# A change to a kernel

A Trainium2 kernel in Tile for eight cores. Each change is traced through the code before it is run; then its result is given, and at the end why.

## The inputs

From the reference program:

~~~python
kernel_name = 'mk_xattn_ffn_d1_seqx_r8_72af74'
~~~

The reference program's inputs, by name, type and shape, before any split over the cores:

~~~text
x: bfloat16 [4, 512, 128]
ctx_1024: bfloat16 [4, 77, 128]
L0_xattn_Wq: bfloat16 [128, 128]
L0_xattn_Wk: bfloat16 [128, 128]
L0_xattn_Wv: bfloat16 [128, 128]
L0_xattn_gru_wih: bfloat16 [384, 128]
L0_xattn_gru_whh: bfloat16 [384, 128]
L0_xattn_gru_bih: bfloat16 [384]
L0_xattn_gru_bhh: bfloat16 [384]
L0_xattn_slot_norm_w: bfloat16 [128]
L0_xattn_input_norm_w: bfloat16 [128]
L0_ffn_Wg: bfloat16 [128, 8]
L0_ffn_Wu: bfloat16 [8, 128, 256]
L0_ffn_Wd: bfloat16 [8, 256, 128]
L0_ffn_W1: bfloat16 [128, 256]
L0_ffn_W2: bfloat16 [256, 128]
~~~

## The kernel

This version passes the check below.

~~~python
import concourse.bass as bass
import concourse.tile as tile
from concourse import mybir
from concourse.libnrt import (
    PhysicalAddress,
    get_dma_mask_from_physical,
    logical_to_physical_core_id,
)
from concourse.masks import make_identity
F32 = mybir.dt.float32
BF = mybir.dt.bfloat16
ALU = mybir.AluOpType
ACTF = mybir.ActivationFunctionType
AX = mybir.AxisListType
ENG = mybir.EngineType
P = 128
D = 128
M = 77
H = 256
E = 8
SCALE = D ** -0.5
EPS_HI, EPS_LO = 9.98377799987793e-07, 1.622538547962904e-09
LN_SCALE = -0.5 * 4.852030263919617
LN_SET = "natural_log_exp_and_others"
TANH_SET = "exp_and_others"
GELU_SET = "gelu_and_others"
def input_shard_spec():
    return {
        "x": (("core_a", "core_b"), "hbm", None),
        "ctx_1024": (("core_a", "core_b"), None, None),
    }
def route(arm, rank, n, skew=False):
    base = arm.logical - arm.logical % 8
    dst = logical_to_physical_core_id(base + rank, arm.node_id_4, trn_type="TRN2")
    mask = get_dma_mask_from_physical(int(arm) % 128, dst)
    got = [e for e in range(16) if mask >> e & 1]
    got = got[-n:] if skew else got[:n]
    assert len(got) == n
    return PhysicalAddress.from_phys(dst).pnc, sum(1 << e for e in got)
def kernel(tc: tile.TileContext, ins: dict, outs: list) -> None:
    nc = tc.nc
    ins = {k: v[:] for k, v in ins.items()}
    x = ins["x"]
    ctx = ins["ctx_1024"]
    out = outs[0][:]
    V, S, G, T = nc.vector, nc.scalar, nc.gpsimd, nc.tensor
    from contextlib import ExitStack
    es = ExitStack()
    with es:
        es.enter_context(tc.manual_schedule(engines={ENG.PE, ENG.Activation, ENG.DVE, ENG.SP}))
        cst = es.enter_context(tc.sbuf_pool(name="cst", bufs=1))
        wk = es.enter_context(tc.sbuf_pool(name="wk", bufs=2))
        xt = cst.tile([P, 2, D], BF, name="xt")
        ctx_sb = cst.tile([M, D], BF, name="ctx_sb")
        wk_ = cst.tile([P, D], BF, name="wk_")
        wq_ = cst.tile([P, D], BF, name="wq_")
        wv_ = cst.tile([P, D], BF, name="wv_")
        wih = cst.tile([P, 3, D], BF, name="wih")
        whh = cst.tile([P, 3, D], BF, name="whh")
        brow = cst.tile([2, 3, D], BF, name="brow")
        bhn = cst.tile([P, 1], BF, name="bhn")
        wn0 = cst.tile([P, 1], BF, name="wn0")
        wn1 = cst.tile([P, 1], BF, name="wn1")
        wg = cst.tile([P, E], BF, name="wg")
        wu = cst.tile([P, E + 1, 2 * D], BF, name="wu")
        wd = cst.tile([P, E + 1, 2, D], BF, name="wd")
        nc.sync.dma_start(out=xt[:], in_=x[0].rearrange("(t p) d -> p t d", t=2))
        S.dma_start(out=wq_[:], in_=ins["L0_xattn_Wq"])
        nc.sync.dma_start(out=wk_[:], in_=ins["L0_xattn_Wk"])
        nc.sync.dma_start(out=wn1[:], in_=ins["L0_xattn_input_norm_w"].rearrange("(d o) -> d o", o=1))
        S.dma_start(out=ctx_sb[:], in_=ctx[0])
        nc.sync.dma_start(out=wn0[:], in_=ins["L0_xattn_slot_norm_w"].rearrange("(d o) -> d o", o=1))
        nc.sync.dma_start(out=wih[:], in_=ins["L0_xattn_gru_wih"].rearrange("(c p) d -> p c d", p=P))
        nc.sync.dma_start(out=wv_[:], in_=ins["L0_xattn_Wv"])
        nc.sync.dma_start(out=whh[:], in_=ins["L0_xattn_gru_whh"].rearrange("(c p) d -> p c d", p=P))
        nc.sync.dma_start(out=brow[0:1], in_=ins["L0_xattn_gru_bih"].rearrange("(o c d) -> o c d", o=1, c=3))
        nc.sync.dma_start(out=brow[1:2], in_=ins["L0_xattn_gru_bhh"].rearrange("(o c d) -> o c d", o=1, c=3))
        nc.sync.dma_start(out=bhn[:], in_=ins["L0_xattn_gru_bhh"][2 * D : 3 * D].rearrange("(d o) -> d o", o=1))
        nc.sync.dma_start(out=wg[:], in_=ins["L0_ffn_Wg"])
        def load_ffn():
            V.memset(wu[:, 0, 0:2], 0.0)
            nc.sync.dma_start(out=wu[:, 0:E], in_=ins["L0_ffn_Wu"].rearrange("e d f -> d e f"))
            nc.sync.dma_start(out=wu[:, E], in_=ins["L0_ffn_W1"])
            nc.sync.dma_start(out=wd[:, 0:E], in_=ins["L0_ffn_Wd"].rearrange("e (p c) d -> p e c d", c=2))
            nc.sync.dma_start(out=wd[:, E], in_=ins["L0_ffn_W2"].rearrange("(p c) d -> p c d", c=2))
        S.preload_act_table_set(LN_SET)
        idb = cst.tile([P, P], BF, name="idb")
        make_identity(nc, idb[:])
        every = cst.tile([64, 8, 2, 2, D], BF, name="every")
        ones = cst.tile([P, P], BF, name="ones")
        V.memset(ones[:], 1.0)
        rcv = cst.tile([M, 6], F32, name="rcv")
        V.memset(rcv[:], 0.0)
        e1 = cst.tile([P, 2], F32, name="e1")
        V.memset(e1[:, 0:1], 1e-11)
        V.memset(e1[:, 1:2], 1e-5)
        eps6 = cst.tile([P, 1], F32, name="eps6")
        V.memset(eps6[:], 1e-6)
        lns = cst.tile([M, 1], F32, name="lns")
        V.memset(lns[:], LN_SCALE)
        invd = cst.tile([P, P], BF, name="invd")
        V.memset(invd[:], 1.0 / D)
        half = cst.tile([2, H], BF, name="half")
        V.memset(half[:], 0.5)
        onr = cst.tile([2, H], BF, name="onr")
        V.memset(onr[:], 1.0)
        cmat = cst.tile([P, P], BF, name="cmat")
        nhalf = cst.tile([P, 2], F32, name="nhalf")
        V.memset(nhalf[:], -0.5)
        epsr = cst.tile([1, P], F32, name="epsr")
        V.memset(epsr[:], 1.0)
        epl = cst.tile([2, M], BF, name="epl")
        V.memset(epl[:], EPS_LO)
        V.memset(epl[0:1], EPS_HI)
        eps2 = cst.tile([1, 2], F32, name="eps2")
        V.memset(eps2[:], 1e-6)
        snd = cst.tile([M, 6], F32, name="snd")
        G.tensor_copy(every[0:1, 0, 0, 0, 0:1], idb[0:1, 0:1])
        G.memset(every[:].rearrange("q r t u d -> q (r t u d)").bitcast(F32), 0.0)
        cc = es.enter_context(
            tc.collective(replica_groups=[list(range(8))], shared_outs=[rcv[:], every[:]], sems=8)
        )
        def swap(k):
            n = 2
            for arm in tc.SwitchCoreId([ENG.Pool], n=512):
                pnc, mask = route(arm, (arm.logical % 8) ^ 1, n)
                cc.remote_dma(
                    rcv[:, k : k + 1], snd[:, k : k + 1], remote_sem=cc.sems[k],
                    pid=pnc, routing_id=arm.pa.rid, dma_engine_mask=mask,
                )
            cc.wait_inc(cc.sems[k], n, acquire=[rcv[:, k : k + 1]])
        gmat = cst.tile([P, M], BF, name="gmat")
        vw = cst.tile([M, 3 * D], BF, name="vw")
        whT = cst.tile([P, 3, D], BF, name="whT")
        wiT = cst.tile([P, 3, D], BF, name="wiT")
        bm = cst.tile([P, 3 * D], BF, name="bm")
        h16 = cst.tile([P, H], BF, name="h16")
        hhf = cst.tile([P, H], BF, name="hhf")
        xT = cst.tile([P, H], BF, name="xT")
        zh = cst.tile([P, H], BF, name="zh")
        p16 = cst.tile([P, H], BF, name="p16")
        rsc = cst.tile([M, 1], F32, name="rsc")
        rss = cst.tile([M, 1], F32, name="rss")
        ctxs = cst.tile([M, D], BF, name="ctxs")
        ctxT2 = cst.tile([P, M], BF, name="ctxT2")
        wgf = cst.tile([P, E], F32, name="wgf")
        bhh_n = cst.tile([P, 1], F32, name="bhh_n")
        sl = [slice(t * P, (t + 1) * P) for t in range(2)]
        def reorder(dst, src):
            V.tensor_copy(
                dst[:].rearrange("p (t u q) -> p t u q", t=2, u=2),
                src[:].rearrange("p (t q u) -> p t u q", t=2, u=2),
            )
        ps1_cm = tc.psum_pool(name="ps1", bufs=1)
        ps1 = ps1_cm.__enter__()
        def bank(tag, shape, dt=F32):
            return ps1.tile(shape, dt, name="ps_" + tag, tag=tag)
        wide = ones[:].rearrange("p (o d) -> p o d", o=1).broadcast_to([P, 4, P])
        def warm(n):
            for _ in range(n):
                T.matmul(idle[:], ones[:], wide, start=True, stop=True)
        idle = bank("c", [P, 4, P])
        warm(6)
        ap = bank("r1", [P, D])
        T.matmul(ap[:], wk_[:], wq_[:], start=True, stop=True)
        st = cst.tile([P, 2, 6], F32, name="st")
        ag = cst.tile([P, 2, 2], F32, name="ag")
        for t in range(2):
            V.bn_stats(st[:, t], xt[:, t])
        for t in range(2):
            V.bn_aggr(ag[:, t], st[:, t])
        lva = cst.tile([P, 2, 2], F32, name="lva")
        vr = cst.tile([P, 2, 2], F32, name="vr")
        S.activation(lva[:, 0], ag[:, :, 1], ACTF.Ln, scale=1.0 + 1e-6, bias=e1[:, 0:1])
        S.activation(vr[:, 0], lva[:, 0], ACTF.Exp, scale=-0.5)
        aT = cst.tile([P, D], BF, name="aT")
        V.tensor_copy(aT[:], ap[:])
        wn1f = cst.tile([P, 1], F32, name="wn1f")
        V.tensor_copy(wn1f[:], wn1[:])
        ctp = bank("r0", [P, M], BF)
        T.transpose(ctp[:], ctx_sb[:], idb[0:M, 0:M])
        warm(1)
        ctxT = cst.tile([P, M], BF, name="ctxT")
        S.activation(ctxT[:], ctp[:], ACTF.Copy, scale=wn1f[:])
        gp = bank("x0", [P, M])
        T.matmul(gp[:], aT[:], ctxT[:], start=True, stop=True)
        sn = cst.tile([P, 2, D], BF, name="sn")
        snT = cst.tile([P, H], BF, name="snT")
        snp = bank("x1", [P, H], BF)
        for t in range(2):
            V.tensor_scalar(sn[:, t], xt[:, t], ag[:, t, 0:1], vr[:, 0, t : t + 1], ALU.subtract, ALU.mult)
            T.transpose(snp[:, sl[t]], sn[:, t], idb[:])
        warm(1)
        V.tensor_scalar(gmat[:], gp[:], wn0[:], None, ALU.mult)
        reorder(snT, snp)
        wTp = bank("z", [P, 3, D], BF)
        for c in range(3):
            T.transpose(wTp[:, c], wih[:, c], idb[:])
        sraw = bank("s", [M, H])
        T.matmul(sraw[:], gmat[:], snT[:], start=True, stop=True)
        warm(1)
        h0 = cst.tile([P, 2, D], BF, name="h0")
        hp = bank("b", [P, H], BF)
        junk = wk.tile([M, D], F32, name="junk")
        cms = wk.tile([M, 1], F32, name="cms")
        lrc = wk.tile([M, 1], F32, name="lrc")
        S.activation(lva[:, 1], ag[:, :, 1], ACTF.Ln, bias=e1[:, 1:2])
        S.activation(vr[:, 1], lva[:, 1], ACTF.Exp, scale=-0.5)
        S.activation(junk[:], ctx_sb[:], ACTF.Square, accum_out=cms[:])
        S.activation(lrc[:], cms[:], ACTF.Ln, scale=1.0 / D, bias=eps6[0:M])
        S.activation(rss[:], lrc[:], ACTF.Exp, scale=-0.5, bias=lns[:])
        S.activation(wiT[:, 0:2], wTp[:, 0:2], ACTF.Copy, scale=0.5)
        S.copy(wiT[:, 2], wTp[:, 2])
        S.activation(rsc[:], lrc[:], ACTF.Exp, scale=-0.5)
        for t in range(2):
            V.tensor_scalar(h0[:, t], xt[:, t], ag[:, t, 0:1], vr[:, 1, t : t + 1], ALU.subtract, ALU.mult)
        bp = bank("r1", [P, 3 * D])
        T.matmul(bp[:], wv_[:], wiT[:].rearrange("p c d -> p (c d)"), start=True, stop=True)
        S.copy(bm[:], bp[:])
        for it in range(3):
            last = it == 2
            km, kz = 2 * it, 2 * it + 1
            nmx = snd[:, km : km + 1]
            zz = snd[:, kz : kz + 1]
            ee = wk.tile([M, H], BF, name="ee")
            if it == 0:
                nm0 = wk.tile([M, 1], F32, name="nm0")
                V.tensor_reduce(nm0[:], sraw[:], AX.X, ALU.max, negate=True)
                V.tensor_scalar(nmx, nm0[:], rss[:], None, ALU.mult)
                S.activation(ee[:], sraw[:], ACTF.Exp, bias=nmx, scale=rss[:], accum_out=zz)
            else:
                lms = wk.tile([M, H], F32, name="lms")
                rsb = wk.tile([M, H], F32, name="rsb")
                S.activation(lms[:], msb[:], ACTF.Ln)
                S.activation(rsb[:], lms[:], ACTF.Exp, scale=-0.5)
                ssn = wk.tile([M, H], F32, name="ssn")
                mx = wk.tile([M, 1], F32, name="mx")
                V.tensor_tensor_reduce(ssn[:], sraw[:], rsb[:], 1.0, -3.0e38, ALU.mult, ALU.max, mx[:])
                V.tensor_scalar(nmx, mx[:], -1.0, None, ALU.mult)
                S.activation(ee[:], ssn[:], ACTF.Exp, bias=nmx, accum_out=zz)
            swap(km)
            if it == 0:
                for t in range(2):
                    T.transpose(hp[:, sl[t]], h0[:, t], idb[:])
                wTp2 = bank("x0", [P, 3, D], BF)
                for c in range(3):
                    T.transpose(wTp2[:, c], whh[:, c], idb[:])
                vp = bank("r0", [M, 3 * D])
                T.matmul(vp[:], ctxT[:], bm[:], start=True, stop=True)
                reorder(h16, hp)
                V.tensor_scalar(whT[:], wTp2[:], 0.5, None, ALU.mult)
                V.tensor_scalar(bhh_n[:], bhn[:], 0.5, None, ALU.mult)
                S.activation(vw[:], vp[:], ACTF.Copy, scale=rsc[:])
                V.tensor_scalar(ctxs[:], ctx_sb[:], rss[:], None, ALU.mult)
            zhp = bank("z", [P, 2, H])
            zp, hnp = zhp[:, 0], zhp[:, 1]
            T.matmul(hnp, whT[:, 2], h16[:], start=True, stop=True)
            T.matmul(zp, brow[:, 1], half[:], start=True, stop=True, skip_group_check=True)
            T.matmul(zp, whT[:, 1], h16[:], start=False, stop=True, skip_group_check=True)
            if it == 0:
                ctp2 = bank("b", [P, M], BF)
                T.transpose(ctp2[:], ctxs[:], idb[0:M, 0:M])
            if it == 1:
                xp = bank("b", [P, H], BF)
                for t in range(2):
                    T.transpose(xp[:, sl[t]], xt[:, t], idb[:])
            xps = [bank("x0", [P, P]), bank("x1", [P, P])]
            for t in range(2):
                T.matmul(xps[t][:], brow[0:1, 2], onr[0:1, 0:P], start=True, stop=True)
            rps = [bank("r0", [P, P])]
            T.matmul(rps[0][:], brow[:, 0], half[:, 0:P], start=True, stop=False)
            T.matmul(rps[0][:], whT[:, 0], h16[:, sl[0]], start=False, stop=True)
            dm = wk.tile([M, 1], F32, name="dm")
            ff = wk.tile([M, 1], F32, name="ff")
            V.tensor_scalar(dm[:], nmx, rcv[:, km : km + 1], 80.0, ALU.subtract, ALU.min)
            S.activation(ff[:], dm[:], ACTF.Exp)
            swap(kz)
            V.tensor_scalar(hhf[:], h16[:], 0.5, None, ALU.mult)
            hns = wk.tile([P, H], F32, name="hns")
            V.tensor_scalar(hns[:], hnp, bhh_n[:], None, ALU.add)
            if it == 0:
                V.tensor_scalar(ctxT2[:], ctp2[:], wn1f[:], None, ALU.mult)
            if it == 1:
                reorder(xT, xp)
            S.preload_act_table_set(TANH_SET)
            rps.append(bank("r1", [P, P]))
            T.matmul(rps[1][:], brow[:, 0], half[:, 0:P], start=True, stop=False)
            T.matmul(rps[1][:], whT[:, 0], h16[:, sl[1]], start=False, stop=True)
            warm(1 if it == 0 else 4)
            if it == 0:
                load_ffn()
            zt = wk.tile([M, 1], F32, name="zt")
            V.scalar_tensor_tensor(zt[:], rcv[:, kz : kz + 1], ff[:], zz, ALU.mult, ALU.add)
            w16 = wk.tile([M, 1], BF, name="w16")
            with nc.allow_low_precision(reason="matmul operand"):
                V.reciprocal(w16[:], zt[:])
            rpb = bank("b", [P, 2 * P])
            rp = rpb[:, 0:2]
            T.matmul(rp, epsr[:], eps2[:], start=True, stop=True)
            for t in range(2):
                T.matmul(rp[:, t : t + 1], ee[:, sl[t]], w16[:], start=False, stop=True, skip_group_check=True)
            warm(2)
            vwz = wk.tile([M, 3 * D], BF, name="vwz")
            V.tensor_scalar(vwz[:], vw[:], w16[:], None, ALU.mult)
            rr = wk.tile([P, 2], BF, name="rr")
            with nc.allow_low_precision(reason="matmul operand"):
                V.reciprocal(rr[:], rp)
            rrb = [rpb[0:M, P : 2 * P], bank("s", [M, P])[:]]
            for t in range(2):
                T.matmul(rrb[t], rr[:, t : t + 1].broadcast_to([P, M]), idb[:], start=True, stop=True, skip_group_check=True)
            warm(1)
            pp = wk.tile([M, H], BF, name="pp")
            tr = wk.tile([P, H], F32, name="tr")
            t1 = wk.tile([P, H], BF, name="t1")
            nn = wk.tile([P, H], BF, name="nn")
            tz = wk.tile([P, H], BF, name="tz")
            for t in range(2):
                V.tensor_tensor(pp[:, sl[t]], ee[:, sl[t]], rrb[t], ALU.mult)
                T.matmul(rps[t][:], vwz[:, 0:D], pp[:, sl[t]], start=False, stop=True, skip_group_check=True)
                T.matmul(xps[t][:], vwz[:, 2 * D : 3 * D], pp[:, sl[t]], start=False, stop=True, skip_group_check=True)
            T.matmul(zp, vwz[:, D : 2 * D], pp[:], start=False, stop=True, skip_group_check=True)
            if last:
                warm(1)
            else:
                msb = bank("b", [M, H])
                T.matmul(msb[:], epl[:], onr[:], start=True, stop=True, skip_group_check=True)
            for t in range(2):
                S.activation(tr[:, sl[t]], rps[t][:], ACTF.Tanh)
                V.scalar_tensor_tensor(t1[:, sl[t]], tr[:, sl[t]], 1.0, hns[:, sl[t]], ALU.add, ALU.mult)
                T.matmul(xps[t][:], idb[:], t1[:, sl[t]], start=False, stop=True, skip_group_check=True)
            if it == 0:
                gp2 = bank("r0", [P, M])
                T.matmul(gp2[:], aT[:], ctxT2[:], start=True, stop=True)
            warm(2 if last else 4)
            S.activation(tz[:], zp, ACTF.Tanh)
            for t in range(2):
                S.activation(nn[:, sl[t]], xps[t][:], ACTF.Tanh)
            zc = wk.tile([P, H], BF, name="zc")
            V.tensor_scalar(zc[:], tz[:], -0.5, 0.5, ALU.mult, ALU.add)
            V.scalar_tensor_tensor(zh[:], tz[:], 1.0, hhf[:], ALU.add, ALU.mult)
            if not last:
                S.preload_act_table_set(LN_SET)
                sq = wk.tile([P, H], BF, name="sq")
                sraw = bank("s", [M, H])
                V.tensor_tensor(p16[:, sl[0]], nn[:, sl[0]], zc[:, sl[0]], ALU.mult)
                V.tensor_tensor(p16[:, sl[1]], nn[:, sl[1]], zc[:, sl[1]], ALU.mult)
                for t in range(2):
                    V.tensor_tensor(h16[:, sl[t]], p16[:, sl[t]], zh[:, sl[t]], ALU.add)
                for t in range(2):
                    V.tensor_tensor(sq[:, sl[t]], h16[:, sl[t]], h16[:, sl[t]], ALU.mult)
                    T.matmul(msb[:, sl[t]], invd[:, 0:M], sq[:, sl[t]], start=False, stop=True, skip_group_check=True)
                if it == 0:
                    V.tensor_scalar(gmat[:], gp2[:], wn0[:], None, ALU.mult)
                T.matmul(sraw[:], gmat[:], h16[:], start=True, stop=True)
                if it == 0:
                    V.tensor_scalar(cmat[:], idb[:], 1.0 / D, None, ALU.subtract)
                    V.tensor_copy(wgf[:], wg[:])
        y16 = cst.tile([P, 2, D], BF, name="y16")
        xh16 = cst.tile([P, H], BF, name="xh16")
        x2f = cst.tile([P, H], F32, name="x2f")
        sq2 = cst.tile([P, H], BF, name="sq2")
        vs2 = cst.tile([P, 2], F32, name="vs2")
        rs2 = cst.tile([P, 2], F32, name="rs2")
        rs16 = cst.tile([P, 2], BF, name="rs16")
        cw = cst.tile([P, 2, E], F32, name="cw")
        x2c = [bank("r0", [P, P]), bank("r1", [P, P])]
        for t in range(2):
            T.matmul(x2c[t][:], cmat[:], xT[:, sl[t]], start=True, stop=False)
            T.matmul(x2c[t][:], cmat[:], zh[:, sl[t]], start=False, stop=False)
        for t in range(2):
            V.tensor_tensor(p16[:, sl[t]], nn[:, sl[t]], zc[:, sl[t]], ALU.mult)
            T.matmul(x2c[t][:], cmat[:], p16[:, sl[t]], start=False, stop=True)
        warm(2)
        vv = [bank("s", [P, 1]), bank("z", [P, 1])]
        for t in range(2):
            S.activation(sq2[:, sl[t]], x2c[t][:], ACTF.Square)
            T.matmul(vv[t][:], sq2[:, sl[t]], invd[:, 0:1], start=True, stop=True)
        S.preload_act_table_set(GELU_SET)
        V.tensor_copy(x2f[:, sl[0]], x2c[0][:])
        for t in range(2):
            V.tensor_scalar(vs2[:, t : t + 1], vv[t][:], 1e-5, None, ALU.add)
            G.tensor_tensor(rs2[:, t : t + 1], vs2[:, t : t + 1], nhalf[:, 0:1], ALU.pow)
            if t == 0:
                V.tensor_copy(x2f[:, sl[1]], x2c[1][:])
        lg = [bank("b", [P, E]), bank("z", [P, E])]
        m8 = cst.tile([P, 2, 8], F32, name="m8")
        ms = cst.tile([P, 2], F32, name="ms")
        nb = cst.tile([P, 2], F32, name="nb")
        th = cst.tile([P, 2, E], F32, name="th")
        mk = cst.tile([P, 2, E], F32, name="mk")
        rb2 = [bank("x0", [P, P]), bank("x1", [P, P])]
        T.matmul(lg[0][:], x2f[:, sl[0]], wgf[:], start=True, stop=True)
        warm(1)
        T.matmul(lg[1][:], x2f[:, sl[1]], wgf[:], start=True, stop=True)
        warm(1)
        def top2(t):
            V.max(m8[:, t], lg[t][:])
            V.tensor_scalar(ms[:, t : t + 1], m8[:, t, 0:1], m8[:, t, 1:2], -0.5, ALU.add, ALU.mult)
        def scale(t):
            V.tensor_copy(rs16[:, t : t + 1], rs2[:, t : t + 1])
            T.matmul(rb2[t][:], rs16[:, t : t + 1].broadcast_to([P, P]), idb[:], start=True, stop=True)
        def bias(t):
            V.tensor_tensor(nb[:, t : t + 1], ms[:, t : t + 1], rs2[:, t : t + 1], ALU.mult)
        def norm(t):
            V.tensor_tensor(xh16[:, sl[t]], x2f[:, sl[t]], rb2[t][:], ALU.mult)
        def gate(t, src):
            S.activation(th[:, t], src, ACTF.Tanh, bias=nb[:, t : t + 1], scale=rs2[:, t : t + 1])
        def mask(t, src):
            V.tensor_scalar(mk[:, t], src, m8[:, t, 1:2], 0.5, ALU.is_ge, ALU.mult)
        def weigh(t):
            V.scalar_tensor_tensor(cw[:, t], th[:, t], 1.0, mk[:, t], ALU.add, ALU.mult)
        top2(0)
        scale(0)
        bias(0)
        gate(0, lg[0][:])
        top2(1)
        scale(1)
        norm(0)
        bias(1)
        gate(1, lg[1][:])
        norm(1)
        hl = cst.tile([P, H], BF, name="hl")
        res = cst.tile([P, H], BF, name="res")
        V.tensor_tensor(hl[:], p16[:], zh[:], ALU.add)
        V.tensor_tensor(res[:], hl[:], xT[:], ALU.add)
        for t in range(2):
            mask(t, lg[t][:])
        ps1_cm.__exit__(None, None, None)
        groups = [
            [(0, E)], [(0, 0), (0, 1)], [(0, 2), (0, 3)], [(0, 4), (0, 5)], [(0, 6), (0, 7)],
            [(1, E), (1, 0)], [(1, 1), (1, 2)], [(1, 3), (1, 4)], [(1, 5), (1, 6)], [(1, 7)],
        ]
        with (
            tc.psum_pool(name="ps4", bufs=3, reuse_waits="tile") as ps4,
            tc.psum_pool(name="ps5", bufs=5, reuse_waits="tile") as ps5,
        ):
            accs = [[None, None], [None, None]]
            pairs = ((0, 0), (0, 2))
            extra = [None]
            ges = {}
            def up(g):
                n = len(groups[g])
                hp = ps4.tile([P, 4, P], F32, name="hpre")
                for i, (t, e) in enumerate(groups[g]):
                    for c in range(2):
                        T.matmul(hp[:, 2 * i + c], wu[:, e, c::2], xh16[:, sl[t]], start=True, stop=True)
                ge = wk.tile([P, 4, P], BF, name="ge", bufs=4)
                S.activation(ge[:, 0 : 2 * n], hp[:, 0 : 2 * n], ACTF.Gelu)
                ges[g] = ge
            def sum_tile():
                return wk.tile([P, D], F32, name="acc", bufs=24)
            def down(g):
                paired = groups[g][0] in pairs
                if paired:
                    y2 = ps5.tile([P, 2, D], F32, name="yp")
                for i, (t, e) in enumerate(groups[g]):
                    yp = y2[:, i] if paired else ps5.tile([P, D], F32, name="yp")[:]
                    for c in range(2):
                        T.matmul(yp, ges[g][:, 2 * i + c], wd[:, e, c], start=c == 0, stop=e != E and c == 1)
                    if e == E:
                        T.matmul(yp, res[:, sl[t]], idb[:], start=False, stop=True)
                    if paired:
                        continue
                    if e == E:
                        accs[t][0] = sum_tile()[:]
                        V.tensor_copy(accs[t][0], yp)
                        continue
                    k = (t + e) % 2 if (t, e) != (1, 0) else 1
                    src, dst = accs[t][k], sum_tile()
                    accs[t][k] = dst[:]
                    if src is None:
                        V.tensor_scalar(dst[:], yp, cw[:, t, e : e + 1], None, ALU.mult)
                    else:
                        V.scalar_tensor_tensor(dst[:], yp, cw[:, t, e : e + 1], src, ALU.mult, ALU.add)
                if paired:
                    t, e = groups[g][0]
                    wy = wk.tile([P, 2, D], F32, name="wy")
                    V.tensor_tensor(
                        wy[:], y2[:],
                        cw[:, t, e : e + 2].rearrange("p (e o) -> p e o", o=1).broadcast_to([P, 2, D]), ALU.mult,
                    )
                    if extra[0] is None:
                        extra[0] = sum_tile()
                        G.tensor_tensor(extra[0][:], wy[:, 0], wy[:, 1], ALU.add)
                    else:
                        pool_add(wy[:, 0])
                        pool_add(wy[:, 1])
            def pool_add(term):
                new = sum_tile()
                G.tensor_tensor(new[:], extra[0][:], term, ALU.add)
                extra[0] = new
            def finish(t):
                if t == 0:
                    pool_add(accs[0][1])
                    G.tensor_tensor(y16[:, 0], extra[0][:], accs[0][0], ALU.add)
                else:
                    V.tensor_tensor(y16[:, 1], accs[1][0], accs[1][1], ALU.add)
                for arm in tc.SwitchCoreId([ENG.Pool], n=512):
                    me = arm.logical % 8
                    pnc, mask = route(arm, 0, 8, skew=me % 2 == 1)
                    for u in range(2):
                        cc.remote_dma(
                            every[:, me, t, u], y16[u * 64 : u * 64 + 64, t],
                            remote_sem=cc.sems[6 + t],
                            pid=pnc, routing_id=arm.pa.rid, dma_engine_mask=mask,
                        )
                    if me == 0 and t == 1:
                        for k in range(2):
                            cc.wait_inc(cc.sems[6 + k], 128, acquire=[every[:, :, k]])
                if t == 1:
                    od = out.rearrange("b (h t q u) d -> q (b h) t (u d)", h=2, t=2, u=2)
                    for k in range(2):
                        nc.sync.dma_start(out=od[:, :, k], in_=every[:, :, k].rearrange("q r u d -> q r (u d)"))
            up(0)
            up(1)
            for t in range(2):
                weigh(t)
            for g in range(len(groups)):
                if g + 2 < len(groups):
                    up(g + 2)
                down(g)
                if g == 5:
                    finish(0)
            finish(1)
~~~

## The check

Each version is built for the chip and then run in the instruction-level simulator with its race detector on. The run must end, and the outputs must be finite and agree with the reference within bounds. A version can fail by a data race, a semaphore race, a deadlock, NaN or inf, wrong values, a read of memory that it has not written, or a refusal by the build. The simulator fills memory that was never written with NaN and refuses most reads of bytes that still belong to an earlier tile. Tile gives a tile its slot at its first write; tiles of one tag take their slots in the order in which the code first writes them, while other ready work may be reordered; a deadlock over slots is found when the kernel is built. The race detector takes semaphore waits and drains, with what follows from them, as order. Queue order serves between TensorE's matmuls and transposes, except in the row-tile case below; on another engine it does not order a compute instruction's write after an earlier compute instruction's read, whatever the distance. It also counts as data races, when nothing orders them, two engines on one PSUM bank and 32-partition quadrant, reads included; two matmuls from different row tiles of one tiling mode into one bank and quadrant; and two Pool instructions in which different Q7 cores both read or both write the same 16 partitions, the cores being counted from each operand's start partition. A wait on an engine's compute instruction covers its earlier compute instructions. Most reads of SBUF or PSUM bytes last written under another tensor's name are refused, padding included.

## Change 1, to the kernel above

~~~diff
--- before.py
+++ after.py
@@ -216,7 +216,6 @@
             V.tensor_scalar(h0[:, t], xt[:, t], ag[:, t, 0:1], vr[:, 1, t : t + 1], ALU.subtract, ALU.mult)
         bp = bank("r1", [P, 3 * D])
         T.matmul(bp[:], wv_[:], wiT[:].rearrange("p c d -> p (c d)"), start=True, stop=True)
-        S.copy(bm[:], bp[:])
         for it in range(3):
             last = it == 2
             km, kz = 2 * it, 2 * it + 1
@@ -227,6 +226,7 @@
                 nm0 = wk.tile([M, 1], F32, name="nm0")
                 V.tensor_reduce(nm0[:], sraw[:], AX.X, ALU.max, negate=True)
                 V.tensor_scalar(nmx, nm0[:], rss[:], None, ALU.mult)
+                V.tensor_copy(bm[:], bp[:])
                 S.activation(ee[:], sraw[:], ACTF.Exp, bias=nmx, scale=rss[:], accum_out=zz)
             else:
                 lms = wk.tile([M, H], F32, name="lms")
@@ -260,10 +260,6 @@
             if it == 0:
                 ctp2 = bank("b", [P, M], BF)
                 T.transpose(ctp2[:], ctxs[:], idb[0:M, 0:M])
-            if it == 1:
-                xp = bank("b", [P, H], BF)
-                for t in range(2):
-                    T.transpose(xp[:, sl[t]], xt[:, t], idb[:])
             xps = [bank("x0", [P, P]), bank("x1", [P, P])]
             for t in range(2):
                 T.matmul(xps[t][:], brow[0:1, 2], onr[0:1, 0:P], start=True, stop=True)
@@ -277,11 +273,8 @@
             swap(kz)
             V.tensor_scalar(hhf[:], h16[:], 0.5, None, ALU.mult)
             hns = wk.tile([P, H], F32, name="hns")
-            V.tensor_scalar(hns[:], hnp, bhh_n[:], None, ALU.add)
-            if it == 0:
-                V.tensor_scalar(ctxT2[:], ctp2[:], wn1f[:], None, ALU.mult)
-            if it == 1:
-                reorder(xT, xp)
+            if it > 0:
+                V.tensor_scalar(hns[:], hnp, bhh_n[:], None, ALU.add)
             S.preload_act_table_set(TANH_SET)
             rps.append(bank("r1", [P, P]))
             T.matmul(rps[1][:], brow[:, 0], half[:, 0:P], start=True, stop=False)
@@ -299,12 +292,15 @@
             T.matmul(rp, epsr[:], eps2[:], start=True, stop=True)
             for t in range(2):
                 T.matmul(rp[:, t : t + 1], ee[:, sl[t]], w16[:], start=False, stop=True, skip_group_check=True)
-            warm(2)
+            warm(1)
             vwz = wk.tile([M, 3 * D], BF, name="vwz")
-            V.tensor_scalar(vwz[:], vw[:], w16[:], None, ALU.mult)
+            if it > 0:
+                V.tensor_scalar(vwz[:], vw[:], w16[:], None, ALU.mult)
             rr = wk.tile([P, 2], BF, name="rr")
             with nc.allow_low_precision(reason="matmul operand"):
                 V.reciprocal(rr[:], rp)
+            if it == 0:
+                V.tensor_scalar(vwz[:], vw[:], w16[:], None, ALU.mult)
             rrb = [rpb[0:M, P : 2 * P], bank("s", [M, P])[:]]
             for t in range(2):
                 T.matmul(rrb[t], rr[:, t : t + 1].broadcast_to([P, M]), idb[:], start=True, stop=True, skip_group_check=True)
@@ -319,6 +315,9 @@
                 T.matmul(rps[t][:], vwz[:, 0:D], pp[:, sl[t]], start=False, stop=True, skip_group_check=True)
                 T.matmul(xps[t][:], vwz[:, 2 * D : 3 * D], pp[:, sl[t]], start=False, stop=True, skip_group_check=True)
             T.matmul(zp, vwz[:, D : 2 * D], pp[:], start=False, stop=True, skip_group_check=True)
+            if it == 0:
+                V.tensor_scalar(hns[:], hnp, bhh_n[:], None, ALU.add)
+                V.tensor_scalar(ctxT2[:], ctp2[:], wn1f[:], None, ALU.mult)
             if last:
                 warm(1)
             else:
@@ -331,6 +330,10 @@
             if it == 0:
                 gp2 = bank("r0", [P, M])
                 T.matmul(gp2[:], aT[:], ctxT2[:], start=True, stop=True)
+            if it == 1:
+                xp = bank("r0", [P, H], BF)
+                for t in range(2):
+                    T.transpose(xp[:, sl[t]], xt[:, t], idb[:])
             warm(2 if last else 4)
             S.activation(tz[:], zp, ACTF.Tanh)
             for t in range(2):
@@ -352,6 +355,8 @@
                 if it == 0:
                     V.tensor_scalar(gmat[:], gp2[:], wn0[:], None, ALU.mult)
                 T.matmul(sraw[:], gmat[:], h16[:], start=True, stop=True)
+                if it == 1:
+                    reorder(xT, xp)
                 if it == 0:
                     V.tensor_scalar(cmat[:], idb[:], 1.0 / D, None, ALU.subtract)
                     V.tensor_copy(wgf[:], wg[:])
~~~

### Trace

1. The diff, hunk by hunk.
   - Hunk 1 removes `S.copy(bm[:], bp[:])`, which reads PSUM tag `r1` and writes SBUF `bm`.
   - Hunk 2 adds `V.tensor_copy(bm[:], bp[:])` in trip 0, between `nmx` and the Exp that writes `ee`.
   - Hunk 3 removes the `xp` transposes (tag `b`, trip 1).
   - Hunk 4 keeps the early `hns` for trips 1 and 2 only, and removes the early `ctxT2` evacuation of `ctp2` and the early `reorder(xT, xp)`.
   - Hunk 5 makes `warm(2)` into `warm(1)` and, in trip 0 only, puts `vwz` after the `rr` reciprocal.
   - Hunk 6 adds trip 0's `hns` (tag `z`) and `ctxT2` (reads `ctp2`, tag `b`) after the `pp` loop.
   - Hunk 7 puts `xp` in tag `r0` in trip 1, after the `t1` loop.
   - Hunk 8 puts `reorder(xT, xp)` after the `sraw` matmul of trip 1.
   - No semaphore, collective count or SBUF shape changes.

2. The `bm` copy. `bp` is `bank("r1", [P, 3 * D])`, 384 fp32 or 1536 bytes, one bank. VectorE may read PSUM, and the output is BF in SBUF, so the operand is legal. The writer of `bp` is `T.matmul(bp[:], wv_[:], wiT...)`, issued before the loop. The reader of `bm` is `T.matmul(vp[:], ctxT[:], bm[:], ...)`, after `swap(km)` in trip 0. On the DVE queue the copy sits behind `V.tensor_scalar(nmx, nm0[:], rss[:], ...)`, which waits for ScalarE's `rss`. That Exp is issued before the `wiT` activations, and neither depends on `bm`. Does the next tile of `r1` come too early? It is `rps.append(bank("r1", [P, P]))`, later in trip 0, and its first matmul can wait for this copy, which waits on nothing that matmul produces. This hunk closes.

3. The move of `xp` to `r0`. In trip 1 the `r0` tiles in code order are `rps[0]`, then `xp`, then trip 2's `rps[0]`. The last accessor of trip 1's `rps[0]` is `S.activation(tr[:, sl[0]], rps[0][:], ACTF.Tanh)`, which precedes the transposes in the code and needs only earlier matmuls. `xp` is `[P, H]` BF, 512 bytes. Its reader, `reorder(xT, xp)`, stands at the end of trip 1, before trip 2's first write to `r0`, and behind DVE work that needs `nn`, `zc` and `h16`, none of which needs `r0` again. `xT` is first read after the loop, in `T.matmul(x2c[t][:], cmat[:], xT[:, sl[t]], ...)`. In trip 0 `gp2` uses the same tag, but `xp` is not made then. Closed by `reorder(xT, xp)` preceding trip 2's `rps`.

4. The late `hns` in trip 0. `hnp` is `zhp[:, 1]` of tag `z`, and `zhp` holds 2 x 256 fp32, which is 2048 bytes, one bank. The read comes after `T.matmul(zp, vwz[:, D : 2 * D], pp[:], ...)` and before `S.activation(tz[:], zp, ACTF.Tanh)`. These are different engines on one bank, so an order is needed; Tile tracks same-bank pairs of two engines inside one tile and serializes them. The first reader of `hns` is `V.scalar_tensor_tensor(t1[:, sl[t]], tr[:, sl[t]], 1.0, hns[:, sl[t]], ...)`, later on the same engine. The value of `hnp` is not altered by the `zp` matmuls: the column range differs, and the `zp` start matmul comes after the complete `hnp` matmul, so cleared bits lose nothing. `hns` closes.

5. The `vwz` order. `V.reciprocal(rr[:], rp)` and `V.tensor_scalar(vwz[:], vw[:], w16[:], ...)` are independent of each other. Both precede the `pp` loop, whose matmuls read `vwz`. Swapping them is harmless. One `warm` fewer only removes a write to `idle`, tag `c`, which nobody reads.

6. The late `ctxT2`. The tag `b` tiles in trip 0, in code order, are:
   - `hp`, read by `reorder(h16, hp)`;
   - `ctp2`, written by `T.transpose(ctp2[:], ctxs[:], idb[0:M, 0:M])`;
   - `rpb = bank("b", [P, 2 * P])`, first written by `T.matmul(rp, epsr[:], eps2[:], start=True, stop=True)`;
   - `msb`, first written by `T.matmul(msb[:], epl[:], onr[:], ...)`.

   The pool is `tc.psum_pool(name="ps1", bufs=1)`, so tag `b` has exactly one slot. `rpb` receives it at its first write, and only once every accessor of `ctp2` is done. Before the change the last accessor, `V.tensor_scalar(ctxT2[:], ctp2[:], wn1f[:], ...)`, stood before the `rpb` line. Now it stands after the `pp` loop, beyond the first write of `rpb`.

7. Does that close a cycle? The kernel opens `tc.manual_schedule(engines={ENG.PE, ENG.Activation, ENG.DVE, ENG.SP})`, which names DVE and PE, so both are taken to keep the order of the code. The DVE order in trip 0 from there on is: `zt`, `w16`, `rr = reciprocal(rp)`, `vwz`, `pp` for t = 0, `pp` for t = 1, `hns`, `ctxT2`. The chain is:
   - `T.matmul(rp, epsr[:], eps2[:], ...)` needs the `b` slot, so it waits for `ctxT2` to have read `ctp2`.
   - `ctxT2` is behind `V.reciprocal(rr[:], rp)` on DVE.
   - `V.reciprocal(rr[:], rp)` reads `rp`, which is `rpb[:, 0:2]`, so it waits for that same matmul.

   The cycle has two engines and no exit. A second strand repeats it: `pp` for t = 0 reads `rrb[0]`, which is `rpb[0:M, P : 2 * P]`, also in the unavailable slot, and DVE must pass that too before `ctxT2`.

8. Could the slot be had another way? Could `ctp2` and `rpb` be different slots? `bank` passes `tag=tag`, both calls give `"b"`, and `bufs=1` holds for the pool. Is there an eighth spare bank? The tags are `c`, `r1`, `r0`, `x0`, `x1`, `z`, `s`, `b`: eight tags of one bank each, and the Trainium skill gives PSUM eight banks per partition. Could DVE run `ctxT2` ahead of `rr`? Only if it were not in the manually scheduled set, and it is. The skill's PSUM page also calls the VectorE queue strict FIFO, so once the order is fixed, a blocked reciprocal holds everything behind it.

9. Could the stale read happen instead, with `rpb` overwriting `ctp2` and a read of another tile's bytes following? That needs `rpb` to be granted the slot while `ctp2` still has a pending accessor. The slot rule waits for the release, so the stall comes first, at the build's scheduling of trip 0.

10. Remaining places. Trip 1's `rpb` follows `msb` of trip 0, whose last reader is `S.activation(lms[:], msb[:], ACTF.Ln)` in trip 1, before the `rpb` line. The removed trip 1 `xp` in `b` leaves that order simpler. `gp2` reads `ctxT2` after the `t1` loop, so its producer is earlier in the code. None of these adds a fault.

11. Weighing. Hunks 1, 2, 3, 5, 7 and 8, and the `hns` half of 4 and 6, close. The `ctxT2` half leaves `ctp2` held in the only slot of tag `b` past the first write of `rpb`, and the read that would free it is queued behind a DVE instruction that needs `rpb`. This holds on every schedule that keeps DVE's order. The forecast is a deadlock over the slot of tag `b` in trip 0, found when the kernel is built.

Verdict before the run: it deadlocks (chance of passing: 3 in 100).

### Result

The version deadlocked.

~~~text
concourse.bass_interp.DeadlockException: Deadlock detected!
Tile ps_b_1332 (needed by I-1333, InstMatmult from kernel.py::292) is waiting for a slot of tag 'b' of pool 'ps1' (bufs=1); all of that tag's slots are held by ps_b_789.
If the tiles on a line above must be live at the same time, raise bufs= for their tag or give some of them another tag.
Core 0, ins I-1334, InstMatmult from kernel.py::294 deadlocked waiting for instruction I-1333, InstMatmult from kernel.py::292 to start in instruction I-1334
Core 0, ins I-1335, InstMatmult from kernel.py::294 deadlocked waiting for instruction I-1333, InstMatmult from kernel.py::292 to start in instruction I-1335
Core 0, ins I-1335, InstMatmult from kernel.py::294 deadlocked waiting for instruction I-1334, InstMatmult from kernel.py::294 to start in instruction I-1335
Core 0, ins I-1336, InstMatmult from kernel.py::161 deadlocked waiting for instruction I-1335, InstMatmult from kernel.py::294 to start in instruction I-1336
Core 0, ins I-1339, InstReciprocal from kernel.py::301 deadlocked waiting for instruction I-1334, InstMatmult from kernel.py::294 to complete in instruction I-1339
Core 0, ins I-1339, InstReciprocal from kernel.py::301 deadlocked waiting for instruction I-1333, InstMatmult from kernel.py::292 to complete in instruction I-1339
Core 0, ins I-1339, InstReciprocal from kernel.py::301 deadlocked waiting for instruction I-1335, InstMatmult from kernel.py::294 to complete in instruction I-1339
Core 0, ins I-1340, InstTensorScalarPtr from kernel.py::303 deadlocked waiting for instruction I-1339, InstReciprocal from kernel.py::301 to start in instruction I-1340
Core 0, ins I-1342, InstMatmult from kernel.py::306 deadlocked waiting for instruction I-1339, InstReciprocal from kernel.py::301 to complete in instruction I-1342
Core 0, ins I-1342, InstMatmult from kernel.py::306 deadlocked waiting for instruction I-1336
~~~

## Trying a fix

Steps 6 and 7 found it: ps_b_1332 is rpb, first written by I-1333; ps_b_789, by step 6's order, is ctp2. The reciprocal I-1339 waits for I-1333 and blocks ctxT2. A repair must read ctp2 before that reciprocal; the former place does, keeping hns late.

~~~diff
--- before.py
+++ after.py
@@ -274,4 +274,6 @@
             V.tensor_scalar(hhf[:], h16[:], 0.5, None, ALU.mult)
             hns = wk.tile([P, H], F32, name="hns")
+            if it == 0:
+                V.tensor_scalar(ctxT2[:], ctp2[:], wn1f[:], None, ALU.mult)
             if it > 0:
                 V.tensor_scalar(hns[:], hnp, bhh_n[:], None, ALU.add)
@@ -318,5 +320,4 @@
             if it == 0:
                 V.tensor_scalar(hns[:], hnp, bhh_n[:], None, ALU.add)
-                V.tensor_scalar(ctxT2[:], ctp2[:], wn1f[:], None, ALU.mult)
             if last:
                 warm(1)
~~~

With `ctxT2` back ahead of `zt`, its inputs come from earlier work, so `ctp2` releases the one slot of tag `b` before `rpb` needs it. No tile or space is added. What remains untested, because the deadlock hid it, includes the late `hns` read of the `z` bank, which Tile orders against `zp`, and `xp` in `r0`, read by `reorder(xT, xp)` before trip 2 writes that tag. Both look closed, so a pass is likely. Chance of passing: 93 in 100.

The patched version passed the check.

The run confirms that reading `ctp2` ahead of the reciprocal frees the slot in time; the patched version was not run on a chip. The patch cures the fault and gives up one part of the change, the late `ctxT2`. A DVE place between `w16` and the `rr` reciprocal would also break the cycle. The "must" in the try is too strict: `ctp2` has to be read before the reciprocal only while the transpose that writes it stays ahead of `rpb`. By the code, that transpose could also move to just after the `pp` loop, ahead of `ctxT2` and `msb`; this was not run. The pass covers the remaining hunks together and tests none alone.

## Why change 1 failed

The rule that decides the case: a tile of a tag with one slot can be first written only when the accesses of the tile that holds the slot are done, so none of those accesses may be queued behind an instruction that needs the new tile, directly or through other instructions. It comes from `bufs=1` in the code and from the message. Before the change, the `ctxT2` line stood above the first write of `rpb`, and that protected these lines.

On a chip. The build stops while the instructions are being ordered, so no program exists and nothing reaches a chip.

The trace in hindsight. Steps 6 and 7 decided it, and both hold. The message prints only `ps_b_789` for the holder; that it is `ctp2` follows from the code order of tag `b` in trip 0.

The result settles the doubt of step 9: the matmul waits for the slot and does not overwrite it. The pass of the patched version agrees with the steps that closed the other hunks, the late `hns` included.

To carry over. When a read of a PSUM tile is moved later in a manually ordered kernel, find the next first write of the same tag with `bufs=1`, and check that no instruction ahead of the moved read on its engine needs that new tile, or waits for work on another engine that is queued behind its first write.
